# A change to a kernel

A Trainium2 kernel in Tile for eight cores. Each change is traced through the code before it is run; then its result is given, and at the end why.

## The inputs

From the reference program:

~~~python
kernel_name = 'mk_macaron_d1_jaxref_r8_2dbc9f'
~~~

The reference program's inputs, by name, type and shape, before any split over the cores:

~~~text
L0_attn_q: bfloat16 [2, 512, 512]
L0_attn_w_qkv: bfloat16 [6144, 512]
L0_attn_w_dense: bfloat16 [512, 4096]
L0_ffn_gate_w: bfloat16 [16, 512]
L0_ffn_w_gate_up: bfloat16 [16, 256, 512]
L0_ffn_w_down: bfloat16 [16, 512, 128]
L0_ffn_shared_w_gate_up: bfloat16 [1024, 512]
L0_ffn_shared_w_down: bfloat16 [512, 512]
~~~

## The kernel

This version passes the check below. Parts that the changes do not touch are left out, as marked.

~~~python
from concourse import mybir
import concourse.bass as bass
from concourse.masks import make_identity, make_causal_mask
BF = mybir.dt.bfloat16
F32 = mybir.dt.float32
AF = mybir.ActivationFunctionType
ALU = mybir.AluOpType
AX = mybir.AxisListType
EIGHT = ("core_a", "core_b", "hbm")
def input_shard_spec():
    return {
        "L0_attn_q": (None, EIGHT, None),
        "L0_attn_w_dense": (None, EIGHT),
        "L0_ffn_w_gate_up": (EIGHT, None, None),
        "L0_ffn_w_down": (EIGHT, None, None),
        "L0_ffn_shared_w_down": (None, EIGHT),
    }
class Op:
    __slots__ = (
        "costs", "fn", "reads", "writes", "uses", "new", "lat", "preds", "succs", "level", "start", "end", "eng", "idx",
        "group", "kind", "table", "where", "xfer", "slot_at",
    )
class Scheduler:
    LAT = {"PE": 0.24, "V": 0.13, "S": 0.16, "P": 0.15, "D": 2.0, "A": 1.7, "Q": 0.0}
    TABLE = 1.28
    COLD = 5.0
    PRE, POST = 0.4, 0.36
    def __init__(self, slots):
        self.ops = []
        self.slots = slots
        self.writer = {}
        self.tag_of = {}
        self.users = {}
        self.group = None
    def op(self, costs, fn, r=(), w=(), use=(), new=(), xfer=None, table=None):
        o = Op()
        o.costs, o.fn, o.reads, o.writes, o.new = costs, fn, list(r), list(w), list(new)
        o.uses = list(use) + [key for _, key in o.new]
        o.xfer, o.table, o.group = xfer, table, self.group
        key = o.writes[0] if o.writes else None
        o.kind = None if self.group is None else self.group + (key[0] if isinstance(key, tuple) else key,)
        o.lat = None if xfer is None else self.PRE + xfer + self.POST
        o.idx = len(self.ops)
        for tag, key in o.new:
            self.tag_of[key] = tag
        for key in o.uses:
            self.users.setdefault(key, []).append(o)
        o.preds = []
        for key in o.reads:
            o.preds += self.writer[key]
        for key in o.writes:
            self.writer.setdefault(key, []).append(o)
        for key in use:
            first = self.users[key][0]
            if first is not o:
                o.preds.append(first)
        o.preds = list({id(p): p for p in o.preds}.values())
        self.ops.append(o)
        return o
    def latency(self, o, eng, to):
        if o.lat is not None:
            return o.lat
        if eng == "PE" and to == "PE":
            return 0.0
        return self.LAT[eng]
# ... lines 66 to 79 left out
    def run(self, prio):
        ops = self.ops
        free = {}
# ... lines 83 to 85 left out
        left = {key: len(u) for key, u in self.users.items()}
        waiting = [len(o.preds) for o in ops]
        ready = [o for o in ops if not o.preds]
        arrive = [0.0] * len(ops)
        order = []
# ... lines 91 to 143 left out
        order.sort(key=lambda o: o.start)
        return order, max(o.end for o in order)
def c_pe(*cols):
    return {"PE": sum(max(c, 64) for c in cols) / 1950.0 + 0.003 * len(cols)}
def c_v(n):
    return n / 960.0 + 0.065
def c_v2(n):
    return n / 1920.0 + 0.065
def c_s(n):
    return n / 1200.0 + 0.055
SLOTS = {
# ... lines 155 to 157 left out
BIAS = {
# ... lines 159 to 195 left out
PIECES = (2, 1, 1)
ENDS = [sum(PIECES[: i + 1]) for i in range(len(PIECES))]
class Kernel:
    def __init__(self, tc, ins, outs):
        self.tc, self.nc, self.ins, self.out = tc, tc.nc, ins, outs[0]
        self.S = Scheduler(SLOTS)
        self.T = {}
        self.n = 0
    def const(self, name, shape, dt):
        self.T[name] = self.cp.tile(shape, dt, name=name)
        return self.T[name]
    def take(self, tag, key, slot):
# ... lines 208 to 219 left out
        self.T[key] = pool.tile(shape, dt, name=f"{tag}{slot}", bufs=1)
    def op(self, costs, fn, r=(), w=(), use=(), new=(), xfer=None, table=None):
        def emit(o):
            for tag, key in new:
                if key not in self.T:
                    self.take(tag, key, o.where[key])
            fn(o.eng)
        return self.S.op(costs, emit, r, w, use, new, xfer, table)
    def copy(self, eng, out, in_):
        if eng == "V":
            self.nc.vector.tensor_copy(out, in_)
        elif eng == "P":
            self.nc.gpsimd.tensor_copy(out, in_)
        else:
            self.nc.scalar.copy(out, in_)
    def buffers(self):
# ... lines 236 to 238 left out
        for b in range(2):
            shapes["c1", b] = [128, 512]
            for r in range(3):
                if (r, b) != (2, 1):
                    shapes["rs", r, b] = [128, 256]
            for r in range(2):
                shapes["ag", r, b] = [128, 4, 512]
        shapes["ag", 2, 0] = [128, 8, 256]
        for q, n in enumerate(PIECES):
            shapes["part", q] = [128, n, 512]
        self.X = {}
        for key, shape in shapes.items():
            self.X[key] = self.cp.tile(shape, BF, name="x_" + "_".join(map(str, key)))[:]
        self.weights = {key: self.X[key] for key in self.X if key[0] in ("c0", "c1")}
        for key, ap in self.weights.items():
            self.X[key] = ap[0:32]
        rows = self.cp.tile([128, 8, 512], BF, name="x_rows")
        for q, n in enumerate(PIECES):
            self.X["rows", q] = rows[q * 32 : q * 32 + 16 * n]
        for half in range(2):
            self.X["ag0", 0, half] = self.X["ag0", 0][:, 2 * half : 2 * half + 2, :]
        self.slot = {key: i for i, key in enumerate(self.X)}
        self.signal = {}
        for r in range(3):
            for b in range(2):
                self.signal[r, b] = len(self.X) + len(self.signal)
        self.sources = {}
        for r in range(3):
            for b in range(2):
                if r == 2:
                    self.sources[r, b] = self.sources[0, b]
                else:
                    self.sources[r, b] = self.cp.tile([128, 4, 512], BF, name=f"src{r}{b}")
        return list(self.X.values())
    def transfer(self, key):
        if key[0] in ("part", "rows"):
            return 0.364 * PIECES[key[1]]
        return {"c0": 0.18, "c1": 0.09}.get(key[0], 0.728 if len(key) == 3 and key[0] == "ag0" else 1.456)
    def send(self, key, src, r, dst=None, **pattern):
        def fn(eng):
            buf = self.X[key]
            sem = self.cc.sems[self.slot[key]]
            inc = self.cc.remote_dma_broadcast_einops(dst(buf) if dst else buf, src(), remote_sem=sem, **pattern)
            self.cc.wait_inc(sem, inc, acquire=[buf])
        self.op({"P": 0.1}, fn, r=r, w=[("X", key)], xfer=self.transfer(key))
    def send_sum(self, r, b):
        src, dst = self.sources[r, b], self.X["rs", r, b]
        def ready(eng):
            signal = self.cc.sems[self.signal[r, b]]
            inst = self.cc.remote_sem_update_broadcast(signal, release_for_reading=[src[:]])
            self.cc.wait_inc(signal, inst.ins.remote_sem_inc(), block_collective=True, acquire=[])
            sem = self.cc.sems[self.slot["rs", r, b]]
            inc = self.cc.remote_dma_broadcast_einops(
                dst, src[:].rearrange("p t h -> p (t h)"), remote_sem=sem, reduce="R (S p) (q f) -> S (p q) f",
                sizes=dict(p=16, q=8), op=ALU.add,
            )
            self.cc.wait_inc(sem, inc, acquire=[dst], acquire_for_writing=[src[:]])
        self.op({"P": 0.6}, ready, r=[("src", r, b)], w=[("X", ("rs", r, b))], xfer=2.913)
    def load(self, key, fn, nbytes, r=()):
        self.op({"D": nbytes / 330e3 + 0.02}, lambda eng: fn(), r=r, w=[key])
    def loads(self):
        nc, ins = self.nc, self.ins
        T = self.T
        x = ins["L0_attn_q"]
        gu = ins["L0_ffn_w_gate_up"].rearrange("e (m p) h -> p (e m) h", p=128)
        sgu = ins["L0_ffn_shared_w_gate_up"]
        wq = ins["L0_attn_w_qkv"]
        wd = ins["L0_ffn_w_down"]
        dma = nc.sync.dma_start
        self.const("x", [128, 512], BF)
        self.const("g_n", [16, 512], BF)
        self.const("gu_n", [128, 4, 512], BF)
        self.const("sgu_n", [128, 512], BF)
        self.const("dn_n", [128, 2, 4, 128], BF)
        self.const("sd_n", [128, 4, 64], BF)
        self.const("xr", [128, 2, 256], BF)
        self.const("qkv_n", [128, 6, 512], BF)
        self.const("wd_n", [128, 4, 512], BF)
        self.load("x", lambda: dma(out=T["x"][:], in_=x.rearrange("b t h -> (b t) h")), 131072)
        for i in range(2):
            self.load(
                ("gu_n", i), lambda i=i: dma(out=T["gu_n"][:, 2 * i : 2 * i + 2, :], in_=gu[:, 2 * i : 2 * i + 2, :]), 262144
            )
        self.load("g_n", lambda: dma(out=T["g_n"][:], in_=ins["L0_ffn_gate_w"][:, :]), 16384)
        for e in range(2):
            self.load(
                ("dn_n", e),
                lambda e=e: dma(out=T["dn_n"][:, e, :, :], in_=wd[e].rearrange("(j p) i -> p j i", p=128)),
                131072,
            )
        self.load(
            "sd_n",
            lambda: dma(out=T["sd_n"][:], in_=ins["L0_ffn_shared_w_down"].rearrange("(j p) i -> p j i", p=128)),
            65536,
        )
        def shared(eng):
            nc.scalar.preload_act_table(AF.Silu)
            pid = nc.scalar.partition_id()
            for m in range(2):
                nc.scalar.dma_start(
                    out=T["sgu_n"][m * 64 : m * 64 + 64, :], in_=sgu[bass.ds(pid * 64 + 512 * m, 64), :]
                )
        self.op({"S": 2.7}, shared, w=["sgu_sent"])
        self.op({"A": 0.2}, lambda eng: None, r=["sgu_sent"], w=["sgu_n"])
        self.load("xr", lambda: dma(out=T["xr"][:], in_=x.rearrange("b t (g f) -> (t g) b f", g=2)), 131072)
    def attention_loads(self):
        nc, ins, T = self.nc, self.ins, self.T
        wq = ins["L0_attn_w_qkv"]
        dma = nc.sync.dma_start
        self.pid = None
        def hold(eng):
            a = self.X["ag0", 0]
            nc.gpsimd.tensor_copy(T["qkv_n"][:, :, 0:1], a[:, 0, 0:6].unsqueeze(2))
            nc.gpsimd.tensor_copy(T["wd_n"][:, :, 0:1], a[:, 0, 0:4].unsqueeze(2))
        self.op({"P": 0.2}, hold, r=[("X", ("ag0", 0, 1))], w=["hold"])
        for key, lo, n in (("k", 4096, 128), ("q", 0, 512), ("v", 5120, 128)):
            m = {"q": 0, "k": 4, "v": 5}[key]
            def fn(lo=lo, n=n, m=m):
                if self.pid is None:
                    self.pid = nc.sync.partition_id()
                dma(
                    out=T["qkv_n"][:, m : m + n // 128, :],
                    in_=wq[bass.ds(self.pid * n + lo, n), :].rearrange("(n p) h -> p n h", p=128),
                )
            self.load((key, "w_n"), fn, n * 1024, r=["hold"])
        self.load(
            "wd_n",
            lambda: dma(out=T["wd_n"][:], in_=ins["L0_attn_w_dense"].rearrange("(j p) c -> p j c", p=128)),
            524288,
            r=["hold"],
        )
    def identity(self):
        nc, T = self.nc, self.T
        self.const("ident", [128, 128], BF)
        self.const("mhalf", [128, 1], F32)
        def ident(eng):
            make_identity(nc, T["ident"][:])
            nc.gpsimd.memset(T["mhalf"][:], -0.5)
        self.op({"P": 0.7}, ident, w=["ident", "mhalf"])
    def constants(self):
        nc, T = self.nc, self.T
        for name, shape, dt in (
            ("identh", [128, 128], BF), ("ones", [128, 128], BF), ("mask", [128, 512], BF), ("evenf", [128, 64], F32), ("sel", [128, 2, 128], BF), ("id2", [32, 16], BF), ("blocks", [128, 48], BF),
        ):
            self.const(name, shape, dt)
        for b in range(2):
            self.const(f"act2{b}", [128, 512], BF)
        def fill(key, ap, value, n, r=("ag0_src",)):
            self.op({"P": n / 1150.0 + 0.03}, lambda eng: nc.gpsimd.memset(ap(), value), r=r, w=[key])
        self.op({"V": 0.14}, lambda eng: nc.vector.memset(T["ones"][:], 1.0), w=["ones"])
        fill("sel0", lambda: T["sel"][:], 0.0, 256)
        for b in range(2):
            fill(("act2", b), lambda b=b: T[f"act2{b}"][64:128, :], 0.0, 512)
        fill("sdT", lambda: T["sdT"][64:128, :], 0.0, 512)
        for key in (("c0", 0), ("c0", 1), ("c1", 0), ("c1", 1)):
            for lo, hi in ((32, 64), (64, 128)):
                w = self.weights["c0",][:, key[1], :] if key[0] == "c0" else self.weights[key]
                fill(("cz", key), lambda w=w, lo=lo, hi=hi: w[lo:hi, :], 0.0, 512)
        self.op(
            {"P": 0.4}, lambda eng: make_causal_mask(nc, T["mask"][:, 384:512], mask_val=-1e30), r=["ag0_src"], w=["mask"]
        )
        fill("mask", lambda: T["mask"][:, 0:384], 0.0, 384)
        def vec_consts(eng):
            nc.vector.tensor_scalar(T["identh"][:], T["ident"][:], 0.5, None, op0=ALU.mult)
            pairs = lambda key: T[key][:].rearrange("p (w g) -> p w g", g=2)
            nc.vector.tensor_copy(T["evenf"][:], pairs("ident")[:, :, 0])
            nc.vector.memset(T["blocks"][:], 0.0)
            nc.vector.tensor_reduce(
                T["blocks"][:, 16:32], T["identh"][:].rearrange("k (r p) -> k p r", p=16), axis=AX.X, op=ALU.max
            )
            nc.vector.tensor_add(T["id2"][:], T["ident"][0:32, 0:16], T["ident"][0:32, 16:32])
        self.op({"V": 0.6}, vec_consts, r=["ident", "ag0_src"], w=["vconst"])
        def sel(eng):
            vpid = nc.vector.partition_id()
            for e in range(2):
                nc.vector.tensor_copy(
                    T["sel"][0:32, e, :], T["id2"][:, bass.ds(vpid * 2 + e, 1)].to_broadcast([32, 128])
                )
        self.op({"V": 0.3}, sel, r=["vconst", "sel0"], w=["sel"])
    def keep_warm(self, order):
        nc, T = self.nc, self.T
        pe = [o for o in order if o.eng == "PE"]
        fillers = []
        last = 0.35
        for i, o in enumerate(pe):
            gap = o.start - last
            if gap > 0.25:
                for q in pe[i:]:
                    if q.new and q.slot_at <= last:
                        break
                else:
# ... lines 430 to 434 left out
        def fill(q, n):
            tag, key = q.new[0]
            if key not in T:
                self.take(tag, key, q.where[key])
            bank = T[key][:].bitcast(F32) if tag == "tp" else T[key][:]
            for _ in range(n):
                nc.tensor.matmul(bank[:, 0:128], lhsT=T["ones"][:], rhs=T["ones"][:], start=True, stop=True)
        todo = [(o.start, 1, lambda o=o: o.fn(o)) for o in order]
        todo += [(t, 0, lambda q=q, n=n: fill(q, n)) for t, q, n in fillers]
        todo.sort(key=lambda x: x[:2])
        for _, _, fn in todo:
            fn()
    def transposes(self, key, r, blocks, out, cols):
        nc, T = self.nc, self.T
        tp = ("tp", key)
        def pe(eng):
            t = T[tp]
            for i, blk in enumerate(blocks()):
                n, m = blk.shape[0], blk.shape[1]
                nc.tensor.transpose(t[0:m, i * 128 : i * 128 + n], blk, T["ident"][0:n, 0:n])
# ... lines 455 to 464 left out
    def ffn_tiles(self):
        for name, shape in (
            ("guT", [128, 4, 512]), ("sguT", [128, 4, 128]), ("dnT", [128, 2, 512]), ("sdT", [128, 512]), ("gT", [128, 4, 16]),
        ):
            self.const(name, shape, BF)
    def ffn_weights(self):
        T = self.T
        def rows(dst, src_key, src, m, key):
            self.transposes(
                key,
                [src_key] + ([] if key in (("guT", 0), ("guT", 1)) else ["first"]),
                lambda: [src()[:, kk * 128 : kk * 128 + 128] for kk in range(4)],
                lambda t: (T[dst][:, :, m * 128 : m * 128 + 128], t[:, 0:512].rearrange("p (k c) -> p k c", k=4)),
                4,
            )
        self.rows = rows
# ... lines 481 to 498 left out
    def attention_weights(self):
        T = self.T
# ... lines 501 to 513 left out
    def first_norm(self):
        nc, T = self.nc, self.T
# ... lines 516 to 520 left out
        def stats(eng):
            nc.vector.bn_stats(T["st0"][:], T["x"][:])
            nc.vector.bn_aggr(T["mv0"][:], T["st0"][:])
            nc.vector.tensor_scalar(T["ve0"][:], T["mv0"][:, 1:2], 1e-5, None, op0=ALU.add)
# ... lines 525 to 539 left out
        tp = ("tp", "first")
        def turn(eng):
            for kk in range(4):
                nc.tensor.transpose(
                    T[tp][:].bitcast(BF)[:, kk * 128 : kk * 128 + 128], T["xn0"][:, kk * 128 : kk * 128 + 128], T["ident"][:]
                )
# ... lines 546 to 564 left out
    def first_route(self):
        nc, T = self.nc, self.T
# ... lines 567 to 580 left out
        ex = ("ex", "first")
        def pe(eng):
            lg = T[ex]
            for kk in range(4):
                nc.tensor.matmul(lg[:, 0:16], lhsT=T["xT"][:, kk, :], rhs=T["gT"][:, kk, :], start=kk == 0, stop=kk == 3)
            for kk in range(4):
                nc.tensor.matmul(lg[:, 16:32], lhsT=T["ones"][:], rhs=T["gT"][:, kk, :], start=kk == 0, stop=kk == 3)
        self.op({"PE": 0.2}, pe, r=["xT", "gT", "ones"], w=["lg0"], new=[("ex", ex)])
        for name, shape in (("gsum", [128, 16]), ("l0", [128, 16])):
            self.const(name, shape, F32)
        def logits(eng):
            nc.vector.tensor_copy(T["gsum"][:], T[ex][:, 16:32])
            self.logits("l0", 128, T[ex][:, 0:16], T["mv0"][:, 0:1], T["rstd0"][:])
# ... lines 594 to 597 left out
        )
    def logits(self, dst, n, raw, mean, rstd):
        nc, T = self.nc, self.T
        out = T[dst][0:n, :]
        nc.vector.scalar_tensor_tensor(
            out=out, in0=T["gsum"][0:n, :], scalar=mean, in1=raw, op0=ALU.mult, op1=ALU.subtract, reverse1=True
        )
        nc.vector.tensor_scalar(out, out, rstd, None, op0=ALU.mult)
    def route(self, name, ex, logits, r, n):
        nc, T = self.nc, self.T
        for nm, shape, dt in (
            ("m8", [128, 8], F32), ("nmid", [128, 1], F32), ("th", [128, 16], F32), ("msk", [128, 16], F32),
            ("cw", [128, 16], F32), ("cc", [128, 32], BF), ("cT", [32, 128], BF),
        ):
            self.const(nm + name, shape, dt)
        t = lambda nm: T[nm + name]
        def top(eng):
            nc.vector.max(t("m8")[0:n, :], logits())
            nc.vector.tensor_scalar(
                t("nmid")[0:n, :], t("m8")[0:n, 0:1], t("m8")[0:n, 1:2], -0.5, op0=ALU.add, op1=ALU.mult
            )
            nc.vector.tensor_scalar(t("msk")[0:n, :], logits(), t("m8")[0:n, 1:2], 0.5, op0=ALU.is_ge, op1=ALU.mult)
        self.op({"V": 0.5}, top, r=r, w=[("top", name)], use=[ex])
        self.op(
            {"S": 0.15},
            lambda eng: nc.scalar.activation(t("th")[0:n, :], logits(), AF.Tanh, bias=t("nmid")[0:n, :]),
            r=[("top", name)],
            w=[("th", name)],
            use=[ex],
            table=("exp", "silu"),
        )
        def weights(eng):
            nc.vector.scalar_tensor_tensor(
                out=t("cw")[0:n, :], in0=t("th")[0:n, :], scalar=1.0, in1=t("msk")[0:n, :], op0=ALU.add, op1=ALU.mult
            )
            nc.vector.tensor_copy(t("cc")[0:n, 0:16], t("cw")[0:n, :])
            nc.vector.tensor_sub(t("cc")[0:n, 16:32], t("cw")[0:n, :], t("cc")[0:n, 0:16])
        self.op({"V": 0.51}, weights, r=[("th", name)], w=[("cc", name)])
        region = lambda: T[ex][0:32, 128:192].bitcast(BF)[:, 0:n]
        self.op(
            {"PE": 0.15},
            lambda eng: nc.tensor.transpose(region(), t("cc")[0:n, :], T["ident"][0:n, 0:n]),
            r=[("cc", name)],
            w=[("ccT", name)],
            use=[ex],
        )
        self.op(
            {"V": 0.13},
            lambda eng: nc.vector.tensor_copy(t("cT")[:, 0:n], region()),
            r=[("ccT", name)],
            w=[("cT", name)],
            use=[ex],
        )
    def by_tile(self, s, b, out, *ins):
        if (s, b) != (1, 1):
            return (out, *ins)
        return (
            out.rearrange("i (q s p) -> i s q p", q=4, s=8),
            *[x.rearrange("i (s q p) -> i s q p", s=8, q=4) for x in ins],
        )
    def ffn(self, s, b):
        nc, T, X = self.nc, self.T, self.X
# ... lines 660 to 663 left out
        else:
            xkey, ckey = ("X", ("ag", 1, b)), ("X", ("c1", b))
            xk = lambda kk: X["ag", 1, b][:, kk, :]
            cT = lambda: self.weights["c1", b]
        ckeys = [ckey, ("cz", ("c0" if s == 0 else "c1", b))]
        early = (s, b) == (0, 1)
        for e in (2, 0, 1) if s else (0, 1, 2):
            g, u, sg, t1, a, cb = [(nm, s, b, e) for nm in ("g", "u", "sg", "t1", "act", "cb")]
            def proj(key, wt, lo, r):
                halves = ((0, 2), (2, 4)) if (s, b) == (0, 0) else ((0, 4),)
                for lo_k, hi_k in halves:
                    def pe(eng, lo_k=lo_k, hi_k=hi_k):
                        for kk in range(lo_k, hi_k):
                            nc.tensor.matmul(
                                T[key][:], lhsT=T[wt][:, kk, lo : lo + 128], rhs=xk(kk), start=kk == 0, stop=kk == 3
                            )
# ... lines 680 to 726 left out
                )
        acts = [("act", s, b, e) for e in range(3)]
        ws = (T["dnT"][:, 0, :], T["dnT"][:, 1, :], T["sdT"][:])
        order = (2, 0, 1)
        def down(bank, t, i, h):
            a = T[f"act2{b}"] if order[i] == 2 else T[acts[order[i]]]
            cols = slice(t * 128, t * 128 + 128) if (s, b) == (1, 1) else slice(t, None, 4)
            nc.tensor.matmul(bank, lhsT=a[:, cols], rhs=ws[order[i]][:, h], start=i == 0, stop=i == 2)
        reads = [[acts[i], "sdT" if i == 2 else ("dnT", i)] for i in order]
        self.project_out(0 if s == 0 else 2, b, down, reads, [[], acts[:1], acts[1:2]])
        self.S.writer.setdefault(("ffn_done", s, b), []).extend(self.S.writer[("src", 0 if s == 0 else 2, b)])
    def project_out(self, r, b, mm, reads, uses):
        nc, T = self.nc, self.T
        src = self.sources[r, b]
        last = (r, b) == (2, 1)
        width = 256 if last else 512
        for t in range(4):
            for lo in range(0, 512, width):
                o = ("o", r, b, t, lo)
                tag = "tp" if lo else "mm"
                bank = lambda o=o, tag=tag: (T[o][:].bitcast(F32) if tag == "tp" else T[o][:])[:, 0:width]
                for i, (rd, us) in enumerate(zip(reads, uses)):
                    part = o if i == len(reads) - 1 else o + (i,)
                    self.op(
                        c_pe(width),
                        lambda eng, bank=bank, t=t, i=i, lo=lo: mm(bank(), t, i, slice(lo, lo + width)),
                        r=rd + ([o + (i - 1,)] if i else []), w=[part], use=us + ([o] if i else []),
                        new=[] if i else [(tag, o)],
                    )
                self.op(
                    {"V": c_v(width), "S": c_s(width)},
                    lambda eng, bank=bank, t=t, lo=lo: self.copy(eng, src[:, t, lo : lo + width], bank()),
                    r=[o], w=[("src", r, b)], use=[o],
                )
            if last and t + 1 in ENDS:
                q = ENDS.index(t + 1)
                self.send(
                    ("part", q), lambda lo=t + 1 - PIECES[q], hi=t + 1: src[:, lo:hi, :], [("src", r, b)],
                    rearrange="R (S p) t f -> S (R p) t f", sizes=dict(p=16),
                )
        if (r, b) != (2, 1):
            self.send_sum(r, b)
    def output(self, b):
        nc, T, X = self.nc, self.T, self.X
        if b == 0:
            y = self.const("y", [128, 256], BF)
            self.op(
                {"V": 0.34},
                lambda eng: nc.vector.scalar_tensor_tensor(
                    out=y[:], in0=X["rs", 2, 0], scalar=0.5, in1=T["xs_1_0"][:], op0=ALU.mult, op1=ALU.add
                ),
                r=[("X", ("rs", 2, 0)), ("acc", 1, 0)], w=["y"],
            )
            self.send(("ag", 2, 0), lambda: y[:], ["y"], repeat="R p f -> S p R f")
            rows = self.out[0].rearrange("(r t) (g f) -> (t g) r f", r=8, g=2)
            self.op({"D": 1.56}, lambda eng: nc.sync.dma_start(out=rows, in_=X["ag", 2, 0]), r=[("X", ("ag", 2, 0))])
            return
        olds = [self.const(f"old{q}", [16 * n, 512], F32) for q, n in enumerate(PIECES)]
        def by_rows(eng):
            for old, n, end in zip(olds, PIECES, ENDS):
                for g in range(2):
                    rows = slice(32 * (end - n) + g, 32 * end, 2)
                    nc.sync.dma_start(out=old[:, g * 256 : g * 256 + 256], in_=T["xs_1_1"][rows, :])
        self.op({"D": 2.0}, by_rows, r=[("acc", 1, 1)], w=["old"])
        for q, (n, end) in enumerate(zip(PIECES, ENDS)):
            acc = ("yq", q)
            y = self.const(f"y{q}", [16 * n, 512], BF)
            def sums(eng, q=q, acc=acc, n=n):
                for t in range(n):
                    lo = 16 - 16 * t
                    nc.tensor.matmul(
                        T[acc][0 : 16 * n, :], lhsT=T["blocks"][:, lo : lo + 16 * n], rhs=X["part", q][:, t, :], start=t == 0,
                        stop=t == n - 1,
                    )
            self.op(c_pe(*[512] * n), sums, r=[("X", ("part", q)), "vconst"], w=[acc], new=[("sc", acc)])
            self.op(
                {"V": c_v(512)},
                lambda eng, q=q, acc=acc, y=y, n=n: nc.vector.tensor_add(y[:], T[acc][0 : 16 * n, :], olds[q][:]),
                r=[acc, "old"], w=[("y", q)], use=[acc],
            )
            self.send(("rows", q), lambda y=y: y[:], [("y", q)], repeat="R p f -> S p R f")
            rows = self.out[1].rearrange("(r n) f -> n r f", r=8)[16 * (end - n) : 16 * end]
            self.op(
                {"D": 0.4}, lambda eng, q=q, rows=rows: nc.sync.dma_start(out=rows, in_=X["rows", q]),
                r=[("X", ("rows", q))],
            )
    def after(self, r, b):
        nc, T, X = self.nc, self.T, self.X
        ex = ("ex", r, b)
        n = f"_{r}_{b}"
        acc = lambda: T["xs" + n][:]
        self.const("xs" + n, [128, 256], F32)
        def begin(eng):
            old = T["xr"][:, b, :] if r == 0 else T[f"xs_{r - 1}_{b}"][:]
            nc.vector.scalar_tensor_tensor(
                out=acc(), in0=X["rs", r, b], scalar=0.5 if r == 0 else 1.0, in1=old, op0=ALU.mult, op1=ALU.add
            )
        self.op(
            {"V": 0.34}, begin, r=[("X", ("rs", r, b)), "xr" if r == 0 else ("acc", r - 1, b)], w=[("acc", r, b)],
        )
        for nm, shape, dt in (
            ("st", [128, 2, 6], F32), ("mv", [128, 2], F32), ("ve", [128, 1], F32),
            ("xn", [128, 256], BF), ("hi", [128, 4, 64], BF), ("xhi", [128, 256], BF), ("xlo", [128, 256], BF),
        ):
            self.const(nm + n, shape, dt)
        t = lambda nm: T[nm + n]
        def stats(eng):
            st = t("st")
            nc.vector.bn_stats(st[:, 0, :], acc())
            nc.vector.stream_shuffle(st[:, 1, :], st[:, 0, :], [i ^ 1 for i in range(32)])
            nc.vector.bn_aggr(t("mv")[:], st[:].rearrange("p h s -> p (h s)"))
            nc.vector.tensor_scalar(t("ve")[:], t("mv")[:, 1:2], 1e-5, None, op0=ALU.add)
        self.op({"V": 0.95}, stats, r=[("acc", r, b)], w=[("ve", r, b)])
        self.op(
            {"P": 0.5},
            lambda eng: nc.gpsimd.tensor_tensor(out=t("mv")[:, 1:2], in0=t("ve")[:], in1=T["mhalf"][:], op=ALU.pow),
            r=[("ve", r, b), "mhalf"], w=[("rstd", r, b)],
        )
        self.op(
            {"V": 0.36},
            lambda eng: nc.vector.tensor_scalar(
                t("xn")[:], acc(), t("mv")[:, 0:1], t("mv")[:, 1:2], op0=ALU.subtract, op1=ALU.mult
            ),
            r=[("rstd", r, b)], w=[("xn", r, b)],
        )
        region = lambda: T[ex][:, 384:512].bitcast(BF)
        def turn(eng):
            for c in range(2):
                nc.tensor.transpose(
                    region()[:, c * 128 : c * 128 + 128], t("xn")[:, c * 128 : c * 128 + 128], T["ident"][:]
                )
        self.op(c_pe(128, 128), turn, r=[("xn", r, b)], w=[("t", r, b)], new=[("ex", ex)])
        by_row = lambda ap: ap.rearrange("p (c w g) -> p g c w", c=2, g=2)
        by_col = lambda ap: ap.rearrange("p (g c) w -> p g c w", g=2)
        self.op(
            {"V": 0.33}, lambda eng: nc.vector.tensor_copy(by_col(t("hi")[:]), by_row(region())), r=[("t", r, b)],
            w=[("hi", r, b)], use=[ex],
        )
        self.send(("ag", r, b), lambda: t("hi")[:], [("hi", r, b)], repeat="R p c t -> S p c (R t)")
        if r == 0:
            return
        self.op(
            {"S": c_s(256), "V": c_v(256), "P": 0.35}, lambda eng: self.copy(eng, t("xhi")[:], acc()), r=[("acc", r, b)],
            w=[("xhi", r, b)],
        )
        self.op(
            {"V": c_v(256)}, lambda eng: nc.vector.tensor_sub(t("xlo")[:], acc(), t("xhi")[:]), r=[("xhi", r, b)],
            w=[("xlo", r, b), ("res", r, b)],
        )
        if r == 1:
            self.S.group = ("route", b)
            self.second_route(b, ex, by_row, by_col)
    def second_route(self, b, ex, by_row, by_col):
        nc, T = self.nc, self.T
        n = f"_1_{b}"
        t = lambda nm: T[nm + n]
        tp = ("tp", "res", b)
        for nm, shape, dt in (("xp", [128, 2, 4, 64], BF), ("l", [64, 16], F32)):
            self.const(nm + n, shape, dt)
        def turn(eng):
            for x, nm in enumerate(("xhi", "xlo")):
                for c in range(2):
                    lo = x * 256 + c * 128
                    nc.tensor.transpose(T[tp][:, lo : lo + 128], t(nm)[:, c * 128 : c * 128 + 128], T["ident"][:])
        self.op(c_pe(*[128] * 4), turn, r=[("xhi", 1, b), ("xlo", 1, b)], w=[tp], new=[("tp", tp)])
        for x in range(2):
            self.op(
                {"V": c_v(256), "S": c_s(256)},
                lambda eng, x=x: self.copy(
                    eng, by_col(t("xp")[:, x, :, :]), by_row(T[tp][:, x * 256 : x * 256 + 256])
                ),
                r=[tp], w=[("xp", b)], use=[tp],
            )
        def pe(eng):
            for i in range(8):
                nc.tensor.matmul(
                    T[ex][0:64, 272:288], lhsT=t("xp")[:, i // 4, i % 4, :], rhs=T["gT"][:, i % 4, :], start=i == 0, stop=i == 7
                )
        self.op({"PE": 0.28}, pe, r=[("xp", b), "gT"], w=[("lg", b)], use=[ex])
        self.op(
            {"PE": 0.18},
            lambda eng: nc.tensor.matmul(
                T[ex][0:64, 288:290], lhsT=T["evenf"][:], rhs=t("mv")[:], start=True, stop=True
            ),
            r=[("rstd", 1, b)], w=[("mv64", b)], use=[ex],
        )
        self.op(
            {"V": 0.4},
            lambda eng: self.logits("l" + n, 64, T[ex][0:64, 272:288], T[ex][0:64, 288:289], T[ex][0:64, 289:290]),
            r=[("lg", b), ("mv64", b), "gsum"], w=[("logits", b)], use=[ex],
        )
        self.route(f"_{b}", ex, lambda: t("l")[:], [("logits", b)], 64)
        self.send(("c1", b), lambda: T[f"cT_{b}"][:, 0:64], [("cT", f"_{b}")], repeat="R p t -> S p (R t)")
    def attention(self, b):
        nc, T, X = self.nc, self.T, self.X
        xkey = ("X", ("ag", 0, b))
        xa = lambda: X["ag", 0, b]
        for nm, shape in (("qkT", [128, 5, 512]), ("v", [128, 4, 128]), ("attnT", [128, 4, 512])):
            self.const(f"{nm}{b}", shape, BF)
        for nm in ("nmax", "ssum", "rsum"):
            self.const(f"{nm}{b}", [128, 4, 4, 1], F32)
        qkT, v, attnT, nmax, ssum, rsum = [T[f"{nm}{b}"] for nm in ("qkT", "v", "attnT", "nmax", "ssum", "rsum")]
        for m in (4, 0, 1, 5, 2, 3):
            o = ("qkv", b, m)
            if m == 5:
                def pe(eng, o=o):
                    for t in range(4):
                        for kk in range(4):
                            nc.tensor.matmul(
                                T[o][:, t * 128 : t * 128 + 128], lhsT=xa()[:, kk, t * 128 : t * 128 + 128],
                                rhs=T["qkvT"][:, kk, 640:768], start=kk == 0, stop=kk == 3,
                            )
# ... lines 939 to 941 left out
                def pe(eng, o=o, m=m):
                    for kk in range(4):
                        nc.tensor.matmul(
                            T[o][:], lhsT=T["qkvT"][:, kk, m * 128 : m * 128 + 128], rhs=xa()[:, kk, :], start=kk == 0,
                            stop=kk == 3,
                        )
# ... lines 948 to 950 left out
                def scaled(eng, o=o, out=out):
                    if eng == "S":
                        nc.scalar.mul(out(), T[o][:], 128.0**-0.5)
                    else:
                        nc.vector.tensor_scalar(out(), T[o][:], 128.0**-0.5, None, op0=ALU.mult)
# ... lines 956 to 961 left out
        for st in range(4):
# ... lines 963 to 968 left out
                def scores(eng, sc=sc, heads=heads, st=st, w=w):
                    for i, h in enumerate(heads):
                        nc.tensor.matmul(
                            T[sc][:, i * w : i * w + w], lhsT=qkT[:, h, st * 128 : st * 128 + 128], rhs=qkT[:, 4, 0:w],
                            start=True, stop=True,
                        )
# ... lines 975 to 1006 left out
                def scale(eng, p=p, view=view, st=st, h0=h0, per=per, w=w):
                    e = nc.gpsimd if eng == "P" else nc.vector
                    e.tensor_mul(view(p), view(p), rsum[:, st, h0 : h0 + per, :].to_broadcast([128, per, w]))
# ... lines 1010 to 1012 left out
            for h0, nh in [(0, 4)] if st < 2 else [(0, 2), (2, 2)]:
                tp = ("tp", b, st, h0)
                groups = [(h - h % per, h % per) for h in range(h0, h0 + nh)]
                blk = st + 1
                def turn(eng, tp=tp, groups=groups, st=st, w=w, blk=blk):
                    for i, (g, j) in enumerate(groups):
                        p = T["p", b, st, g]
                        for t in range(blk):
                            c = (i * blk + t) * 128
                            nc.tensor.transpose(
                                T[tp][:, c : c + 128], p[:, j * w + t * 128 : j * w + t * 128 + 128], T["ident"][:]
                            )
# ... lines 1025 to 1029 left out
                def back(eng, tp=tp, pT=pT, h0=h0, nh=nh, blk=blk):
                    self.copy(
                        eng,
                        T[pT][:, 0:blk, h0 : h0 + nh, :].rearrange("p t h s -> p h t s"),
                        T[tp][:, 0 : nh * blk * 128].rearrange("p (h t s) -> p h t s", h=nh, t=blk),
                    )
# ... lines 1036 to 1040 left out
            def pv(eng, o=o, pT=pT, blk=blk):
                for t in range(blk):
                    nc.tensor.matmul(
                        T[o][:], lhsT=v[:, t, :], rhs=T[pT][:, t, :, :].rearrange("p h s -> p (h s)"), start=t == 0,
                        stop=t == blk - 1,
                    )
            self.op(c_pe(*[512] * blk), pv, r=[("pTw", b, st), ("qkvo", b, 5)], w=[o], use=[pT], new=[("mm", o)])
            self.op(
                {"V": c_v(512), "S": c_s(512)},
                lambda eng, o=o, st=st: self.copy(
                    eng, attnT[:, :, st * 128 : st * 128 + 128], T[o][:].rearrange("p (h s) -> p h s", h=4)
                ),
                r=[o], w=[("attnT", b)], use=[o],
            )
        def dense(bank, t, h, cols):
            nc.tensor.matmul(bank, lhsT=attnT[:, h, t::4], rhs=T["wdT"][:, h, cols], start=h == 0, stop=h == 3)
        self.project_out(1, b, dense, [[("attnT", b), ("wdT", h)] for h in range(4)], [[]] * 4)
    def build(self):
        self.loads()
        self.identity()
        self.ffn_tiles()
        self.first_norm()
        self.constants()
        self.ffn_weights()
        self.first_route()
        self.attention_loads()
        self.S.group = ("weights", 0)
        self.attention_weights()
        for b in range(2):
            for name, stage in (
                ("ffn0", lambda: self.ffn(0, b)), ("after0", lambda: self.after(0, b)), ("attn", lambda: self.attention(b)),
                ("after1", lambda: self.after(1, b)), ("ffn1", lambda: self.ffn(1, b)), ("out", lambda: self.output(b)),
            ):
                self.S.group = (name, b)
                stage()
        self.S.levels()
        order, _ = self.S.run(lambda o: o.level + BIAS.get(o.group, 0.0) + BIAS.get(o.kind, 0.0))
        self.keep_warm(order)
def kernel(tc, ins, outs):
    k = Kernel(tc, ins, outs)
    with (
# ... lines 1082 to 1094 left out
~~~

## The check

Each version is built for the chip and then run in the instruction-level simulator with its race detector on. The run must end, and the outputs must be finite and agree with the reference within bounds. A version can fail by a data race, a semaphore race, a deadlock, NaN or inf, wrong values, a read of memory that it has not written, or a refusal by the build. The simulator fills memory that was never written with NaN and refuses most reads of bytes that still belong to an earlier tile. Tile gives a tile its slot at its first write; tiles of one tag take their slots in the order in which the code first writes them, while other ready work may be reordered; a deadlock over slots is found when the kernel is built.

## Change 1, to the kernel above

~~~diff
--- before.py
+++ after.py
@@ -255,13 +255,17 @@
         rows = self.cp.tile([128, 8, 512], BF, name="x_rows")
         for q, n in enumerate(PIECES):
             self.X["rows", q] = rows[q * 32 : q * 32 + 16 * n]
+        self.sums = {key[1:]: self.X.pop(key) for key in list(self.X) if key[0] == "rs"}
+        for (r, b), ap in self.sums.items():
+            for h in range(2):
+                self.X["rs", r, b, h] = ap[h * 64 : h * 64 + 64]
         for half in range(2):
             self.X["ag0", 0, half] = self.X["ag0", 0][:, 2 * half : 2 * half + 2, :]
         self.slot = {key: i for i, key in enumerate(self.X)}
         self.signal = {}
-        for r in range(3):
-            for b in range(2):
-                self.signal[r, b] = len(self.X) + len(self.signal)
+        for key in self.X:
+            if key[0] == "rs":
+                self.signal[key[1:]] = len(self.X) + len(self.signal)
         self.sources = {}
         for r in range(3):
             for b in range(2):
@@ -281,19 +285,19 @@
             inc = self.cc.remote_dma_broadcast_einops(dst(buf) if dst else buf, src(), remote_sem=sem, **pattern)
             self.cc.wait_inc(sem, inc, acquire=[buf])
         self.op({"P": 0.1}, fn, r=r, w=[("X", key)], xfer=self.transfer(key))
-    def send_sum(self, r, b):
-        src, dst = self.sources[r, b], self.X["rs", r, b]
+    def send_sum(self, r, b, h):
+        src, dst = self.sources[r, b][:, 2 * h : 2 * h + 2, :], self.X["rs", r, b, h]
         def ready(eng):
-            signal = self.cc.sems[self.signal[r, b]]
-            inst = self.cc.remote_sem_update_broadcast(signal, release_for_reading=[src[:]])
+            signal = self.cc.sems[self.signal[r, b, h]]
+            inst = self.cc.remote_sem_update_broadcast(signal, release_for_reading=[src])
             self.cc.wait_inc(signal, inst.ins.remote_sem_inc(), block_collective=True, acquire=[])
-            sem = self.cc.sems[self.slot["rs", r, b]]
+            sem = self.cc.sems[self.slot["rs", r, b, h]]
             inc = self.cc.remote_dma_broadcast_einops(
-                dst, src[:].rearrange("p t h -> p (t h)"), remote_sem=sem, reduce="R (S p) (q f) -> S (p q) f",
-                sizes=dict(p=16, q=8), op=ALU.add,
-            )
-            self.cc.wait_inc(sem, inc, acquire=[dst], acquire_for_writing=[src[:]])
-        self.op({"P": 0.6}, ready, r=[("src", r, b)], w=[("X", ("rs", r, b))], xfer=2.913)
+                dst, src.rearrange("p t h -> p (t h)"), remote_sem=sem, reduce="R (S p) (q f) -> S (q p) f",
+                sizes=dict(p=16, q=4), op=ALU.add,
+            )
+            self.cc.wait_inc(sem, inc, acquire=[dst], acquire_for_writing=[src])
+        self.op({"P": 0.6}, ready, r=[("src", r, b)], w=[("X", ("rs", r, b))], xfer=1.46)
     def load(self, key, fn, nbytes, r=()):
         self.op({"D": nbytes / 330e3 + 0.02}, lambda eng: fn(), r=r, w=[key])
     def loads(self):
@@ -340,7 +344,6 @@
                 )
         self.op({"S": 2.7}, shared, w=["sgu_sent"])
         self.op({"A": 0.2}, lambda eng: None, r=["sgu_sent"], w=["sgu_n"])
-        self.load("xr", lambda: dma(out=T["xr"][:], in_=x.rearrange("b t (g f) -> (t g) b f", g=2)), 131072)
     def attention_loads(self):
         nc, ins, T = self.nc, self.ins, self.T
         wq = ins["L0_attn_w_qkv"]
@@ -361,6 +364,15 @@
                     in_=wq[bass.ds(self.pid * n + lo, n), :].rearrange("(n p) h -> p n h", p=128),
                 )
             self.load((key, "w_n"), fn, n * 1024, r=["hold"])
+        x = ins["L0_attn_q"]
+        def half_rows():
+            for t in range(4):
+                for g in range(2):
+                    dma(
+                        out=T["xr"][32 * t + 16 * g : 32 * t + 16 * g + 16, :, :],
+                        in_=x[:, 16 * t : 16 * t + 16, 256 * g : 256 * g + 256].rearrange("b p f -> p b f"),
+                    )
+        self.load("xr", half_rows, 131072, r=["hold"])
         self.load(
             "wd_n",
             lambda: dma(out=T["wd_n"][:], in_=ins["L0_attn_w_dense"].rearrange("(j p) c -> p j c", p=128)),
@@ -378,7 +390,7 @@
     def constants(self):
         nc, T = self.nc, self.T
         for name, shape, dt in (
-            ("identh", [128, 128], BF), ("ones", [128, 128], BF), ("mask", [128, 512], BF), ("evenf", [128, 64], F32), ("sel", [128, 2, 128], BF), ("id2", [32, 16], BF), ("blocks", [128, 48], BF),
+            ("identh", [128, 128], BF), ("perm", [128, 128], BF), ("ones", [128, 128], BF), ("mask", [128, 512], BF), ("evenf", [128, 64], F32), ("sel", [128, 2, 128], BF), ("id2", [32, 16], BF), ("blocks", [128, 48], BF),
         ):
             self.const(name, shape, dt)
         for b in range(2):
@@ -400,14 +412,15 @@
         fill("mask", lambda: T["mask"][:, 0:384], 0.0, 384)
         def vec_consts(eng):
             nc.vector.tensor_scalar(T["identh"][:], T["ident"][:], 0.5, None, op0=ALU.mult)
-            pairs = lambda key: T[key][:].rearrange("p (w g) -> p w g", g=2)
-            nc.vector.tensor_copy(T["evenf"][:], pairs("ident")[:, :, 0])
+            half_rows = T["ident"][:].rearrange("i (t g p) -> i g t p", t=4, g=2)
+            nc.vector.tensor_copy(T["perm"][:].rearrange("i (g t p) -> i g t p", t=4, g=2), half_rows)
+            nc.vector.tensor_copy(T["evenf"][:].rearrange("i (t p) -> i t p", t=4), half_rows[:, 0])
             nc.vector.memset(T["blocks"][:], 0.0)
             nc.vector.tensor_reduce(
                 T["blocks"][:, 16:32], T["identh"][:].rearrange("k (r p) -> k p r", p=16), axis=AX.X, op=ALU.max
             )
             nc.vector.tensor_add(T["id2"][:], T["ident"][0:32, 0:16], T["ident"][0:32, 16:32])
-        self.op({"V": 0.6}, vec_consts, r=["ident", "ag0_src"], w=["vconst"])
+        self.op({"V": 0.75}, vec_consts, r=["ident", "ag0_src"], w=["vconst"])
         def sel(eng):
             vpid = nc.vector.partition_id()
             for e in range(2):
@@ -649,8 +662,6 @@
             use=[ex],
         )
     def by_tile(self, s, b, out, *ins):
-        if (s, b) != (1, 1):
-            return (out, *ins)
         return (
             out.rearrange("i (q s p) -> i s q p", q=4, s=8),
             *[x.rearrange("i (s q p) -> i s q p", s=8, q=4) for x in ins],
@@ -730,8 +741,7 @@
         order = (2, 0, 1)
         def down(bank, t, i, h):
             a = T[f"act2{b}"] if order[i] == 2 else T[acts[order[i]]]
-            cols = slice(t * 128, t * 128 + 128) if (s, b) == (1, 1) else slice(t, None, 4)
-            nc.tensor.matmul(bank, lhsT=a[:, cols], rhs=ws[order[i]][:, h], start=i == 0, stop=i == 2)
+            nc.tensor.matmul(bank, lhsT=a[:, t * 128 : t * 128 + 128], rhs=ws[order[i]][:, h], start=i == 0, stop=i == 2)
         reads = [[acts[i], "sdT" if i == 2 else ("dnT", i)] for i in order]
         self.project_out(0 if s == 0 else 2, b, down, reads, [[], acts[:1], acts[1:2]])
         self.S.writer.setdefault(("ffn_done", s, b), []).extend(self.S.writer[("src", 0 if s == 0 else 2, b)])
@@ -758,14 +768,14 @@
                     lambda eng, bank=bank, t=t, lo=lo: self.copy(eng, src[:, t, lo : lo + width], bank()),
                     r=[o], w=[("src", r, b)], use=[o],
                 )
+            if not last and t % 2:
+                self.send_sum(r, b, t // 2)
             if last and t + 1 in ENDS:
                 q = ENDS.index(t + 1)
                 self.send(
                     ("part", q), lambda lo=t + 1 - PIECES[q], hi=t + 1: src[:, lo:hi, :], [("src", r, b)],
                     rearrange="R (S p) t f -> S (R p) t f", sizes=dict(p=16),
                 )
-        if (r, b) != (2, 1):
-            self.send_sum(r, b)
     def output(self, b):
         nc, T, X = self.nc, self.T, self.X
         if b == 0:
@@ -773,20 +783,28 @@
             self.op(
                 {"V": 0.34},
                 lambda eng: nc.vector.scalar_tensor_tensor(
-                    out=y[:], in0=X["rs", 2, 0], scalar=0.5, in1=T["xs_1_0"][:], op0=ALU.mult, op1=ALU.add
+                    out=y[:], in0=self.sums[2, 0], scalar=0.5, in1=T["xs_1_0"][:], op0=ALU.mult, op1=ALU.add
                 ),
                 r=[("X", ("rs", 2, 0)), ("acc", 1, 0)], w=["y"],
             )
             self.send(("ag", 2, 0), lambda: y[:], ["y"], repeat="R p f -> S p R f")
-            rows = self.out[0].rearrange("(r t) (g f) -> (t g) r f", r=8, g=2)
-            self.op({"D": 1.56}, lambda eng: nc.sync.dma_start(out=rows, in_=X["ag", 2, 0]), r=[("X", ("ag", 2, 0))])
+            rows = self.out[0].rearrange("(r t p) (g f) -> t g p r f", r=8, t=4, g=2)
+            def store(eng):
+                for t in range(4):
+                    for g in range(2):
+                        lo = 32 * t + 16 * g
+                        nc.sync.dma_start(out=rows[t, g], in_=X["ag", 2, 0][lo : lo + 16])
+            self.op({"D": 1.56}, store, r=[("X", ("ag", 2, 0))])
             return
         olds = [self.const(f"old{q}", [16 * n, 512], F32) for q, n in enumerate(PIECES)]
         def by_rows(eng):
             for old, n, end in zip(olds, PIECES, ENDS):
-                for g in range(2):
-                    rows = slice(32 * (end - n) + g, 32 * end, 2)
-                    nc.sync.dma_start(out=old[:, g * 256 : g * 256 + 256], in_=T["xs_1_1"][rows, :])
+                for t in range(n):
+                    for g in range(2):
+                        lo = 32 * (end - n + t) + 16 * g
+                        nc.sync.dma_start(
+                            out=old[16 * t : 16 * t + 16, g * 256 : g * 256 + 256], in_=T["xs_1_1"][lo : lo + 16, :]
+                        )
         self.op({"D": 2.0}, by_rows, r=[("acc", 1, 1)], w=["old"])
         for q, (n, end) in enumerate(zip(PIECES, ENDS)):
             acc = ("yq", q)
@@ -819,7 +837,7 @@
         def begin(eng):
             old = T["xr"][:, b, :] if r == 0 else T[f"xs_{r - 1}_{b}"][:]
             nc.vector.scalar_tensor_tensor(
-                out=acc(), in0=X["rs", r, b], scalar=0.5 if r == 0 else 1.0, in1=old, op0=ALU.mult, op1=ALU.add
+                out=acc(), in0=self.sums[r, b], scalar=0.5 if r == 0 else 1.0, in1=old, op0=ALU.mult, op1=ALU.add
             )
         self.op(
             {"V": 0.34}, begin, r=[("X", ("rs", r, b)), "xr" if r == 0 else ("acc", r - 1, b)], w=[("acc", r, b)],
@@ -833,7 +851,7 @@
         def stats(eng):
             st = t("st")
             nc.vector.bn_stats(st[:, 0, :], acc())
-            nc.vector.stream_shuffle(st[:, 1, :], st[:, 0, :], [i ^ 1 for i in range(32)])
+            nc.vector.stream_shuffle(st[:, 1, :], st[:, 0, :], [i ^ 16 for i in range(32)])
             nc.vector.bn_aggr(t("mv")[:], st[:].rearrange("p h s -> p (h s)"))
             nc.vector.tensor_scalar(t("ve")[:], t("mv")[:, 1:2], 1e-5, None, op0=ALU.add)
         self.op({"V": 0.95}, stats, r=[("acc", r, b)], w=[("ve", r, b)])
@@ -849,14 +867,15 @@
             ),
             r=[("rstd", r, b)], w=[("xn", r, b)],
         )
-        region = lambda: T[ex][:, 384:512].bitcast(BF)
+        region = lambda: T[ex][:, 256:512]
         def turn(eng):
             for c in range(2):
-                nc.tensor.transpose(
-                    region()[:, c * 128 : c * 128 + 128], t("xn")[:, c * 128 : c * 128 + 128], T["ident"][:]
-                )
-        self.op(c_pe(128, 128), turn, r=[("xn", r, b)], w=[("t", r, b)], new=[("ex", ex)])
-        by_row = lambda ap: ap.rearrange("p (c w g) -> p g c w", c=2, g=2)
+                nc.tensor.matmul(
+                    region()[:, c * 128 : c * 128 + 128], lhsT=t("xn")[:, c * 128 : c * 128 + 128], rhs=T["perm"][:],
+                    start=True, stop=True,
+                )
+        self.op(c_pe(128, 128), turn, r=[("xn", r, b), "vconst"], w=[("t", r, b)], new=[("ex", ex)])
+        by_row = lambda ap: ap.rearrange("p (c g w) -> p g c w", c=2, g=2)
         by_col = lambda ap: ap.rearrange("p (g c) w -> p g c w", g=2)
         self.op(
             {"V": 0.33}, lambda eng: nc.vector.tensor_copy(by_col(t("hi")[:]), by_row(region())), r=[("t", r, b)],
@@ -887,32 +906,35 @@
             for x, nm in enumerate(("xhi", "xlo")):
                 for c in range(2):
                     lo = x * 256 + c * 128
-                    nc.tensor.transpose(T[tp][:, lo : lo + 128], t(nm)[:, c * 128 : c * 128 + 128], T["ident"][:])
+                    nc.tensor.matmul(
+                        T[tp][:].bitcast(F32)[:, lo : lo + 128], lhsT=t(nm)[:, c * 128 : c * 128 + 128], rhs=T["perm"][:],
+                        start=True, stop=True,
+                    )
         self.op(c_pe(*[128] * 4), turn, r=[("xhi", 1, b), ("xlo", 1, b)], w=[tp], new=[("tp", tp)])
         for x in range(2):
             self.op(
                 {"V": c_v(256), "S": c_s(256)},
                 lambda eng, x=x: self.copy(
-                    eng, by_col(t("xp")[:, x, :, :]), by_row(T[tp][:, x * 256 : x * 256 + 256])
+                    eng, by_col(t("xp")[:, x, :, :]), by_row(T[tp][:].bitcast(F32)[:, x * 256 : x * 256 + 256])
                 ),
                 r=[tp], w=[("xp", b)], use=[tp],
             )
         def pe(eng):
             for i in range(8):
                 nc.tensor.matmul(
-                    T[ex][0:64, 272:288], lhsT=t("xp")[:, i // 4, i % 4, :], rhs=T["gT"][:, i % 4, :], start=i == 0, stop=i == 7
+                    T[ex][0:64, 192:208], lhsT=t("xp")[:, i // 4, i % 4, :], rhs=T["gT"][:, i % 4, :], start=i == 0, stop=i == 7
                 )
         self.op({"PE": 0.28}, pe, r=[("xp", b), "gT"], w=[("lg", b)], use=[ex])
         self.op(
             {"PE": 0.18},
             lambda eng: nc.tensor.matmul(
-                T[ex][0:64, 288:290], lhsT=T["evenf"][:], rhs=t("mv")[:], start=True, stop=True
+                T[ex][0:64, 208:210], lhsT=T["evenf"][:], rhs=t("mv")[:], start=True, stop=True
             ),
             r=[("rstd", 1, b)], w=[("mv64", b)], use=[ex],
         )
         self.op(
             {"V": 0.4},
-            lambda eng: self.logits("l" + n, 64, T[ex][0:64, 272:288], T[ex][0:64, 288:289], T[ex][0:64, 289:290]),
+            lambda eng: self.logits("l" + n, 64, T[ex][0:64, 192:208], T[ex][0:64, 208:209], T[ex][0:64, 209:210]),
             r=[("lg", b), ("mv64", b), "gsum"], w=[("logits", b)], use=[ex],
         )
         self.route(f"_{b}", ex, lambda: t("l")[:], [("logits", b)], 64)
@@ -1053,7 +1075,7 @@
                 r=[o], w=[("attnT", b)], use=[o],
             )
         def dense(bank, t, h, cols):
-            nc.tensor.matmul(bank, lhsT=attnT[:, h, t::4], rhs=T["wdT"][:, h, cols], start=h == 0, stop=h == 3)
+            nc.tensor.matmul(bank, lhsT=attnT[:, h, :].rearrange("d (s q p) -> d q s p", s=8, q=4)[:, t], rhs=T["wdT"][:, h, cols], start=h == 0, stop=h == 3)
         self.project_out(1, b, dense, [[("attnT", b), ("wdT", h)] for h in range(4)], [[]] * 4)
     def build(self):
         self.loads()
~~~

### Trace

1. Hunks in order.
 - buffers: the five `("rs", r, b)` keys move to `self.sums`. Ten `("rs", r, b, h)` keys on partitions 64h..64h+63 replace them in `self.X`, and signals become one per half.
 - send_sum: works on `[:, 2h:2h+2, :]`, q=4, row order `(q p)`.
 - loads/attention_loads: `xr` moves behind `hold` as eight DMAs.
 - constants: adds `perm` [128,128] BF; `evenf` takes the new order.
 - by_tile/down: the (1,1) layout is used for all.
 - project_out: a send after t=1 and after t=3.
 - output: store and `old` are re-cut.
 - after: in0 is `self.sums`, shuffle is i^16, the transpose becomes a matmul with `perm` into ex columns 256:512 in fp32.
 - second_route: the same in tp; logits move to columns 192:210.
 - dense: three-dim lhsT.

2. Semaphores. The pop iterates `list(self.X)`, so the dictionary may change. The second loop adds to `self.signal` only. `self.slot` is built after the halves are added, so ten halves get ten slots; the signals follow at len(X)+0..9, all distinct. The (2,1) key is excluded, and `if not last` never sends it. Signals grow from 6 to 10 and slots by 5. The allocation of `cc.sems` is in the left-out part of `kernel`, so its size is not followed.

3. Row layout. In `down`, tile t takes columns t*128.., which by_tile's output `(q s p)` makes q=t, column s*16+p, token s*64+16t+p. Source partition S*16+p thus holds token 16t+p of core S. For h=0 the free axis is (t', g, f), 2*512 = 4*256, so q = 2t'+g and destination row = 32t'+16g+p. For h=1 the base 64 gives 32t+16g+p with t=2,3. Last row: t=3, g=1, p=15 gives 127. Each destination half is [64,256], which fits.

4. Does `xr` match? It writes rows 32t+16g.. from `x[:, 16t:16t+16, 256g:256g+256]`, viewed p b f: [16,2,256] into [16,2,256]. This agrees with step 3. The loads run after `hold`, which does not touch `xr`; the writer key exists before `after(0, b)` because `attention_loads` is called first in `build`. The `r=[..."xr"...]` read closes the order.

5. Is the first half sent before its source is written? At t=1, `self.send_sum(r, b, t // 2)` comes after the copy ops of t=0 and t=1, and `r=[("src", r, b)]` takes every writer recorded so far. At t=3 it takes four. Later copies write `src[:, 2]` and `[:, 3]`, outside the released half. `begin` reads key `("X", ("rs", r, b))`, to which both sends append, so it is placed after both; its full-tile access overlaps both `acquire=[dst]` halves.

6. Reuse of a source: `sources[2, b]` is `sources[0, b]`. Each half has `acquire_for_writing=[src]`, and the two halves cover t=0..3, so the r=2 copies are held until the r=0 reduce has read. Each half has its own signal, waited with `block_collective=True`. The order of sends comes from one schedule for all cores, so no core meets them in another order by the printed lines.

7. Can the reduce be expressed? Formerly rows `(p q)` merged into one run of 128 rows. Now `(q p)` leaves q stepping 16 partitions in the destination while p walks source partitions. The Trainium skill warns that a non-leading SBUF dim stepping whole partitions mis-addresses, unless a destination is walked through a shape register or the blocking is split into several DMAs. How `remote_dma_broadcast_einops` splits its pattern is not printed; this stays a risk, not a finding.

8. Constants. `half_rows` is ident as i g t p, 2*4*16 = 128; perm column (g t p) has its one at row t*32+g*16+p. `evenf` [128,64] takes g=0, in order (t p), token 16t+p. Both sides of each copy have equal shapes, with three free dims at most. SBUF growth is 256 bytes for `perm`. `pairs` has no other printed use inside the function.

9. Matmul replacing the transpose: out[f, j] = xn[row(j), f], columns (g, w). Thus `by_row` as `p (c g w) -> p g c w` gives w=64 from 256 = 2*2*64. The output is fp32 in 256:512 of a 512-column bank, legal for TensorE with bf16 operands, and exact since `perm` is 0/1. `"vconst"` is read in `turn`. In second_route it is not listed, but acc(1,b) descends through attention and `ag` 0 from that `turn`, so `perm` is written first.

10. PSUM overlap in ex: transposed data 256:512, route's `region` 128:192, logits 192:208, mean/rstd 208:210: disjoint. start=True clears the bits of the bank, not its data; the eight-step `lg` group is issued as one block, and no other start falls inside its emission. In tp, fp32 columns reach 384+128 = 512, exactly one bank, since attention uses 4*2*128 = 1024 bf16 columns there. ScalarE and VectorE may read fp32 PSUM.

11. Statistics: partner of row 32t+16g+p is that row ^16, inside a 32-partition quadrant, so `i ^ 16` pairs the two halves. `evenf` then picks g=0 rows carrying mean and rstd of the whole token.

12. Output. `rows[t, g]` is [16, 8, 256] against `X["ag", 2, 0][lo:lo+16]` of [16,8,256]. For `old`, q=0 (n=2, end=2): lo 0,16,32,48 into rows 0..31; q=2 (n=1, end=4): lo 96,112 into rows 0..15. These are tokens 16t+p, as `blocks` sums them for the part pieces.

13. by_tile for other (s, b): the callers lie in left-out lines of `ffn`, so whether every act writer goes through it cannot be confirmed. The view itself is already used for (1,1).

14. Dense: `attnT[:, h, :]` viewed d q s p at [:, t] is [128, 8, 16], strides 64 and 1, 128 columns from offset 16t. Column s*16+p is token s*64+16t+p, the layout of step 3. Partition comes from dim 0 and the later dims step along the row, so the skill's rule on partitions is met. The weight count stays 128. Whether the builder wants a flat stationary operand is not settled by any printed line; no printed lhsT had a third dim, so this remains a modest build risk.

15. Weighing: every printed layout agrees from source to store, and the ordering is carried by keys and half-wise acquires. The riskiest access is the half-sum into `dst` read by `begin`; `self.cc.wait_inc(sem, inc, acquire=[dst], acquire_for_writing=[src])`, issued for both halves, closes it. Left open are the `(q p)` pattern and the three-dim lhsT, either of which would show first as a build refusal. The forecast is a pass.

Verdict before the run: it passes the check (chance of passing: 70 in 100).

### Result

The version was refused by the build.

~~~text
AssertionError: matmul: the stationary operand (lhsT) lowers to [[2048, 128], [64, 8], [1, 16]], which must be a [K, M] pattern with exactly one free dimension (got 3 dims including the partition dim); slice or rearrange lhsT so its free dims merge (the compiler back end: "RHS AP can only have one free dimension")
~~~

## Trying a fix

Step 14 of the trace found this and left it as a build risk: the view of `attnT` in `dense` is the message's 128 rows of 4 * 512 = 2048 elements, then `[64, 8], [1, 16]`. The repair stores `attnT` tile by tile when PSUM is copied out, so each stationary operand is one run.

~~~diff
--- before.py
+++ after.py
@@ -1070,11 +1070,18 @@
             self.op(
                 {"V": c_v(512), "S": c_s(512)},
-                lambda eng, o=o, st=st: self.copy(
-                    eng, attnT[:, :, st * 128 : st * 128 + 128], T[o][:].rearrange("p (h s) -> p h s", h=4)
-                ),
+                lambda eng, o=o, st=st: [
+                    self.copy(
+                        eng,
+                        attnT[:].rearrange("d h (q s p) -> d h s q p", q=4, s=8)[:, :, 2 * st + i],
+                        T[o][:].rearrange("d (h s q p) -> d h s q p", h=4, s=2, q=4)[:, :, i],
+                    )
+                    for i in range(2)
+                ],
                 r=[o], w=[("attnT", b)], use=[o],
             )
         def dense(bank, t, h, cols):
-            nc.tensor.matmul(bank, lhsT=attnT[:, h, :].rearrange("d (s q p) -> d q s p", s=8, q=4)[:, t], rhs=T["wdT"][:, h, cols], start=h == 0, stop=h == 3)
+            nc.tensor.matmul(
+                bank, lhsT=attnT[:, h, t * 128 : t * 128 + 128], rhs=T["wdT"][:, h, cols], start=h == 0, stop=h == 3
+            )
         self.project_out(1, b, dense, [[("attnT", b), ("wdT", h)] for h in range(4)], [[]] * 4)
     def build(self):
~~~

Each lhsT is now 128 adjacent columns. Block `st` holds cores 2*st and 2*st+1, and each of its two copies moves [128, 4, 4, 16], three free dims, to columns 128q+16s+p; the four blocks fill all 512 columns. The copies stay in one op, so the keys hold. What remains is a fault that the refusal hid: the semaphore total in left-out lines, the later half-sums, or the left-out callers of `by_tile`. A pass is likelier. Chance of passing: 72 in 100.

The patched version passed the check.

The run confirms that the build accepts the contiguous slices and that two copies per `st` place the right values; the patched version was not run on a chip. The patch cures the fault and keeps the change's row layout. It gives up one copy instruction per `st` for two, while the op's cost entry still describes one. Reordering `attnT` into a second tile before `dense` would be another place, at the price of space.

## Why change 1 failed

The rule that decides comes from the message: the stationary operand must have exactly one free dimension, so its later dims have to merge. Two dims of count above 1 merge only where the outer step equals the inner count times the inner step, here 16*1, and the view steps further. Before the change, `attnT[:, h, t::4]` met the rule with a single dim of step 4 and count 128.

On a chip. The build refuses this version, so no program exists and nothing reaches a chip.

The trace in hindsight. Step 14 weighed its finding wrongly. It wrote down the refused pattern itself, "[128, 8, 16], strides 64 and 1", and then tested it against the skill's rule on partitions and the weight count, neither of which bears on the number of free dimensions. It noted that "no printed lhsT had a third dim" and still called this "a modest build risk". Step 15 rightly said that such a fault would show as a build refusal, yet it forecast a pass and named the half-sum read by `begin` as the riskiest access. It said the same of the `(q p)` pattern without giving support; the Trainium skill's page on DMA, "DMA: Bandwidth & Descriptors", says that an SBUF access pattern whose later dim steps whole partitions builds and runs but mis-addresses the data.

The printed code held a strong hint. `by_tile` reorders the activations when they are written, and `down` then takes `a[:, t * 128 : t * 128 + 128]`. The old `dense` used a single-step slice.

Step 7 left the `(q p)` reduce as a risk; the patched version keeps that pattern and passes the check, though how the helper splits it is still not printed. Step 8 counts "three free dims at most" for the constants, which suits a copy on VectorE but says nothing of a stationary operand.

To carry over. When a change reorders the columns of a matmul's lhsT by a rearranged view, write out its [step, count] pairs and check that all free dims merge into one; a view that is fine for a copy may be refused there.
